# Conditioned denoiser: attention stages, four Mamba layers, feed-forwards, final cross attention

A Trainium2 kernel in raw Bass, and a series of changes to it. Each change is traced through the code, then its result is given.

`build` runs the entries of `STAGES` in order on one core, keeping the activations in `core.X` and joining the engines by counted semaphores. The `mamba` stage walks `LAYERS` times 24 chunks of 192 tokens as 96 steps, written as `Fori` loops over `l` and `half` with 12 unrolled steps. A step has 16 units: GpSimd builds `fed`, the Vector engine scans `da` and multiplies into `hc`, and the tensor engine sums `hc` into `ybank`; four units make up one of four row tiles, which `gate` then finishes. During step n the engines also prepare the following chunk into the other half of `x`, `z`, `dt`, `u` and `bc`. `unit_done`, `summed` and `gated` start with seeds made by the Vector engine, so that waits for slots never used yet are already met.

## The inputs

The reference program's inputs, by name, type and shape:

~~~text
x: float32 [8, 512, 256]
ctx_768: float32 [8, 64, 192]
L0_xattn_Wq1: float32 [256, 1024]
L0_xattn_Wk1: float32 [256, 1024]
L0_xattn_Wv1: float32 [256, 1024]
L0_xattn_Wo1: float32 [1024, 256]
L0_xattn_bo1: float32 [256]
L0_xattn_Wq2: float32 [256, 1024]
L0_xattn_Wk2: float32 [192, 1024]
L0_xattn_Wv2: float32 [192, 1024]
L0_xattn_Wo2: float32 [1024, 256]
L0_xattn_bo2: float32 [256]
L0_xattn_Wp: float32 [256, 2048]
L0_xattn_bp: float32 [2048]
L0_xattn_W2: float32 [1024, 256]
L0_xattn_b2: float32 [256]
L0_xattn_g1: float32 [256]
L0_xattn_be1: float32 [256]
L0_xattn_g2: float32 [256]
L0_xattn_be2: float32 [256]
L0_xattn_g3: float32 [256]
L0_xattn_be3: float32 [256]
L1_xattn_pre_w1: float32 [192, 256]
L1_xattn_pre_w2: float32 [256, 256]
L1_xattn_norm_w: float32 [4, 256]
L1_xattn_in_proj_w: float32 [4, 1024, 256]
L1_xattn_conv_w: float32 [4, 512, 4]
L1_xattn_conv_b: float32 [4, 512]
L1_xattn_x_proj_w: float32 [4, 48, 512]
L1_xattn_dt_proj_w: float32 [4, 512, 16]
L1_xattn_dt_proj_b: float32 [4, 512]
L1_xattn_A_log: float32 [4, 512, 16]
L1_xattn_D_param: float32 [4, 512]
L1_xattn_out_proj_w: float32 [4, 256, 512]
L1_xattn_final_norm_w: float32 [256]
L2_xattn_ln1_w: float32 [256]
L2_xattn_ln1_b: float32 [256]
L2_xattn_ln2_w: float32 [192]
L2_xattn_ln2_b: float32 [192]
L2_xattn_ln3_w: float32 [256]
L2_xattn_ln3_b: float32 [256]
L2_xattn_Wq: float32 [256, 256]
L2_xattn_Wkv: float32 [192, 512]
L2_xattn_Wproj: float32 [256, 256]
L2_xattn_bproj: float32 [256]
L2_xattn_W1: float32 [256, 1024]
L2_xattn_b1: float32 [1024]
L2_xattn_W2: float32 [1024, 256]
L2_xattn_b2: float32 [256]
L3_xattn_Wq: float32 [256, 256]
L3_xattn_bq: float32 [256]
L3_xattn_Wk: float32 [256, 192]
L3_xattn_bk: float32 [256]
L3_xattn_Wv: float32 [256, 192]
L3_xattn_bv: float32 [256]
L3_xattn_Wd: float32 [256, 256]
L3_xattn_bd: float32 [256]
L3_xattn_g_q: float32 [256]
L3_xattn_be_q: float32 [256]
L3_xattn_g_kv: float32 [192]
L3_xattn_be_kv: float32 [192]
~~~

## The kernel

This version passes the check below. Parts that the changes do not touch are left out, as marked.

~~~python
from contextlib import ExitStack
import concourse.bass as bass
from concourse import mybir
F32 = mybir.dt.float32
ALU = mybir.AluOpType
ACT = mybir.ActivationFunctionType
AX = mybir.AxisListType
P = 128
B, T, D, DC = 8, 512, 256, 192
PRE, S1 = 64, 576
KD = D // P
M = 64
H0, DH0 = 16, 64
INNER = H0 * DH0
HID = 4 * D
LAYERS, DI, DS, DTR, TAPS = 4, 512, 16, 16, 4
KI = DI // P
EPS = 1e-5
TC = 192
NCH = S1 // TC
CROWS = (P, DC - P)
VEC_SIZES = [
# ... lines 23 to 27 left out
VEC = {}
# ... lines 29 to 32 left out
NVEC = _at
class Count:
    def __init__(self, n=0):
        self.before, self.n = 0, n
    def __call__(self, ahead=0):
        return self.before + (self.n + ahead)
    def add(self, k=1):
        self.n += k
    def round(self, i, share, start=0):
        self.before, self.n = i * share + start, 0
class Core:
    def __init__(self, nc, ctx, dram):
        self.nc, self.ctx, self.dram = nc, ctx, dram
        sb = lambda name, shape: ctx.enter_context(nc.sbuf_tensor(name, shape, F32))
# ... lines 47 to 54 left out
        self.banks = ctx.enter_context(nc.psum_tensor("banks", [P, 8, 512], F32))
# ... lines 56 to 63 left out
    def sem(self, name):
        return self.ctx.enter_context(self.nc.semaphore(name))
    def v(self, name, j=0, n=1):
        at = VEC[name][0] + j
        return self.vec[:, at:at + n]
    def area(self, at, *shape):
        n = 1
        for s in shape:
            n *= s
        names = "abcd"[:len(shape)]
        view = self.work[:, at:at + n]
        if len(shape) > 1:
            view = view.rearrange(f"p ({' '.join(names)}) -> p {' '.join(names)}", **dict(zip(names[1:], shape[1:])))
        return view, at + n
def wview(core, side, at, rows, n):
    return core.weights[side][:, at:at + rows * n].rearrange("p (k n) -> p k n", k=rows)
class Lanes:
    def __init__(self, core, stage):
        self.v_full, self.v_free = core.sem(f"{stage}_v_full"), core.sem(f"{stage}_v_free")
        self.s_full, self.s_free = core.sem(f"{stage}_s_full"), core.sem(f"{stage}_s_free")
class Norm:
    def __init__(self, core, stage):
        self.squared = core.sem(f"{stage}_squared")
        self.rstd = core.sem(f"{stage}_rstd")
        self.scaled = core.sem(f"{stage}_scaled")
        self.ready = core.sem(f"{stage}_normed")
# ... lines 90 to 102 left out
def norm_pe(e, core, nm, ln, V, S, n, x, mean, squared, N):
    e.wait_ge(ln.v_free, V())
    for k, (r, ap) in enumerate(x):
        mm = e.matmul(core.lane_v[:, 0:N], mean[0:r, :], ap, start=(k == 0), stop=(k == len(x) - 1))
    mm.then_inc(ln.v_full, 1)
    V.add()
    e.wait_ge(ln.s_free, S())
    e.wait_ge(nm.squared, n + 1)
    for k, (r, _) in enumerate(x):
        mm = e.matmul(core.lane_s[:, 0:N], mean[0:r, :], squared[0:r, k, :], start=(k == 0), stop=(k == len(x) - 1))
    mm.then_inc(ln.s_full, 1)
    S.add()
# ... lines 115 to 141 left out
UNITS = 2
def self_attention(core):
# ... lines 144 to 165 left out
    V_SHARE, S_SHARE = 1 + 12 + 4 + 2, 1 + 12 + 4
    x_in = lambda b: [(P, core.X[:, k, b, PRE:S1]) for k in range(KD)]
    with core.nc.Block() as block:
        @block.sync
        def _(e):
            d = core.dram
            load_weights(e, core, 1, [(0, d["L0_xattn_Wq2"]), (2048, d["L0_xattn_Wk2"]), (4096, d["L0_xattn_Wv2"]),
                                      (6144, d["L0_xattn_Wo2"])])
        @block.tensor
        def _(e):
            V, S = Count(), Count()
# ... lines 177 to 245 left out
        def _(e):
            V, S = Count(), Count()
            e.wait_ge(core.loaded, LOADS)
            with e.Fori(0, B) as b:
# ... lines 250 to 252 left out
                for w in range(2):
                    for m in range(0, 8, 2):
                        e.wait_ge(ln.v_full, V(1))
                        if w == 0:
                            e.tensor_scalar(q[:, m, :], core.lane_v, DH0 ** -0.5, None, ALU.mult).then_inc(ln.v_free, 1)
                        else:
                            e.tensor_copy(k_[:, m, :], core.lane_v).then_inc(ln.v_free, 1)
                        V.add()
# ... lines 261 to 264 left out
                for h in range(H0 + 1):
# ... lines 266 to 277 left out
                    if h < H0:
                        for u in range(UNITS):
# ... lines 280 to 284 left out
                            for j in range(2):
                                last = e.tensor_scalar(probs[:, slot, j, :], probs[:, slot, j, :], rsum[:, slot, j:j + 1],
                                                       None, ALU.mult)
                            last.then_inc(p_ready, 1)
                    if h > 0 and g % 4 == 1:
# ... lines 290 to 299 left out
        def _(e):
            V, S = Count(), Count()
# ... lines 302 to 335 left out
def lanes_of(core, ln, V, S):
    return ((core.lane_v, ln.v_free, ln.v_full, V), (core.lane_s, ln.s_free, ln.s_full, S))
def norm_context(core, nth, g, be, out, squared, std):
    ln, nm = core.context_lanes, core.context_norm
    x = [(r, core.C[0:r, k, :]) for k, r in enumerate(CROWS)]
    N = B * M
# ... lines 342 to 344 left out
        def _(e):
            norm_pe(e, core, nm, ln, *counts(), nth, x, core.mean_c, squared, N)
        @block.vector
        def _(e):
            norm_dve(e, core, nm, ln, *counts(), nth, x, out, std, out, g, N)
        @block.scalar
        def _(e):
            norm_act(e, core, nm, ln, *counts(), nth, CROWS, out, squared, std, out, be, N)
def cross_attention(core, name, side, weights, heads, width, norm, bias, ctx_norm, prefetch):
# ... lines 354 to 371 left out
    if ctx_norm:
        context, at = core.area(at, 2, B * M)
        norm_context(core, 0, ctx_norm[0], ctx_norm[1], context, squared, std)
    else:
        context = core.C
    wq, wk, wv, wo = (wview(core, side, c, r, n) for c, r, n in weights)
# ... lines 378 to 387 left out
    V_GROUPS = inner // 512 if inner > 512 else 1
    v_cols = inner // V_GROUPS
    V_SHARE, S_SHARE = 1 + 1 + V_GROUPS + tiles + 2, 1 + tiles
    QT = T // P
    x_in = lambda b: [(P, core.X[:, k, b, PRE:S1]) for k in range(KD)]
    with core.nc.Block() as block:
        @block.sync
        def _(e):
            prefetch(e)
# ... lines 397 to 413 left out
        def _(e):
            V, S = Count(), Count()
# ... lines 416 to 483 left out
        def _(e):
            V, S = Count(), Count()
# ... lines 486 to 494 left out
            with e.Fori(0, B) as b:
# ... lines 496 to 512 left out
                for m in range(0, tiles, 2):
                    e.wait_ge(ln.v_full, V(1))
                    e.tensor_scalar(q[:, m, :], core.lane_v, width ** -0.5, None, ALU.mult).then_inc(ln.v_free, 1)
                    V.add()
                for i in range(QT + 2):
# ... lines 518 to 552 left out
        def _(e):
            V, S = Count(), Count()
# ... lines 555 to 575 left out
def cross_attention_0(core):
    d = core.dram
    cross_attention(core, "cross0", 1, [(0, 2, INNER), (2048, 2, INNER), (4096, 2, INNER), (6144, 8, D)], H0, DH0,
                    ("g2", "be2"), "bo2", None,
                    lambda e: load_weights(e, core, 0, [(0, d["L0_xattn_Wp"]), (4096, d["L0_xattn_W2"])]))
def feed_forward(core, name, side, w1, w2, norm, b1, b2, gated, prefetch):
# ... lines 582 to 590 left out
    V_SHARE, S_SHARE = (1 + 8 + 2, 1 + 8) if gated else (1 + 4 + 2, 1 + 4)
    x_in = lambda b: [(P, core.X[:, k, b, PRE:S1]) for k in range(KD)]
    if gated:
        groups = [g for m in range(8) for g in ((1, 8 + m), (0, m))]
    else:
        groups = [(m % 2, m) for m in range(8)]
    with core.nc.Block() as block:
        @block.sync
        def _(e):
            prefetch(e)
        @block.tensor
        def _(e):
            V, S = Count(), Count()
            e.wait_ge(core.w_loaded[side], core.w_count[side])
            with e.Fori(0, B) as b:
# ... lines 606 to 618 left out
                e.wait_ge(ln.s_free, S())
                if not gated:
                    e.wait_ge(gelu_done, 4 * b + 4)
                for m in range(KD):
# ... lines 623 to 628 left out
        def _(e):
            V, S = Count(), Count()
            with e.Fori(0, B) as b:
# ... lines 632 to 634 left out
                for which, m in groups:
# ... lines 636 to 638 left out
                    e.wait_ge(ln.v_full, V(1))
                    if gated:
                        e.wait_ge(ln.s_free, S())
                        e.scalar_tensor_tensor(out=hidden[:, m, :], in0=core.lane_v, scalar=core.v(b1, m), in1=gate[:, m % 2, :],
                                               op0=ALU.add, op1=ALU.mult).then_inc(ln.v_free, 1)
                    else:
                        e.tensor_scalar(hidden[:, m, :], core.lane_v, core.v(b1, m), None, ALU.add).then_inc(ln.v_free, 1)
                    V.add()
                for m in range(KD):
# ... lines 648 to 653 left out
        def _(e):
            V, S = Count(), Count()
            with e.Fori(0, B) as b:
# ... lines 657 to 659 left out
                for which, m in groups:
                    if which == 1:
                        e.wait_ge(ln.s_full, S(1))
                        if gated:
                            if m - 8 >= 2:
                                e.wait_ge(ln.v_free, V(-1))
                            to = gate[:, m % 2, :]
                        else:
                            to = hidden[:, m, :]
                        e.activation(to, core.lane_s, ACT.Gelu, bias=core.v(b1, m)).then_inc(ln.s_free, 1)
                        S.add()
                    else:
                        V.add()
                        if not gated:
                            e.wait_ge(ln.v_free, V())
                            e.activation(hidden[:, m, :], hidden[:, m, :], ACT.Gelu).then_inc(gelu_done, 1)
def feed_forward_0(core):
    d = core.dram
    feed_forward(core, "ff0", 0, wview(core, 0, 0, 2, 2048), wview(core, 0, 4096, 8, D), ("g3", "be3"), "bp", "b2_0", True,
                 lambda e: load_mamba(e, core, 0))
def cross_attention_2(core):
    cross_attention(core, "cross2", 0, [(0, 2, D), (512, 2, D), (1024, 2, D), (1536, 2, D)], 16, 16,
                    ("l1w", "l1b"), "bproj", ("l2w", "l2b"), lambda e: load_last(e, core))
def feed_forward_2(core):
    feed_forward(core, "ff2", 0, wview(core, 0, 2048, 2, HID), wview(core, 0, 4096, 8, D), ("l3w", "l3b"), "b1", "b2_2", False,
                 lambda e: None)
def load_second(e, core):
    d = core.dram
    kv = d["L2_xattn_Wkv"]
    load_weights(e, core, 0, [(0, d["L2_xattn_Wq"]), (512, kv[:, 0:D]), (1024, kv[:, D:2 * D]), (1536, d["L2_xattn_Wproj"]),
                              (2048, d["L2_xattn_W1"]), (4096, d["L2_xattn_W2"])])
def load_last(e, core):
    d = core.dram
    load_weights(e, core, 1, [(0, d["L3_Wq"]), (512, d["L3_Wk"]), (1024, d["L3_Wv"]), (1536, d["L3_Wd"])])
def last_attention(core):
# ... lines 695 to 719 left out
    V_SHARE, S_SHARE = 1 + 2 + 1 + 1 + 2, 1 + 1 + 1
    x_in = lambda b: [(P, core.X[:, k, b, PRE:S1]) for k in range(KD)]
    QT = T // P
    with core.nc.Block() as block:
        @block.gpsimd
        def _(e):
            with e.Fori(0, B) as b:
                e.wait_ge(ln.v_free, b * V_SHARE)
                for k, r in enumerate(CROWS):
                    own = context[0:r, k, bass.ts(b, M)]
                    last = e.tensor_tensor(ctx1[0:r, k, :], own, core.one[0:r, 0:1].to_broadcast([r, M]), ALU.mult)
                last.then_inc(ctx_ready, 1)
        @block.tensor
        def _(e):
            V, S = Count(), Count()
# ... lines 735 to 787 left out
        def _(e):
            V, S = Count(), Count()
            with e.Fori(0, B) as b:
# ... lines 791 to 794 left out
                for m in range(KD):
                    last = e.tensor_scalar(kT[:, m, :], core.lane_v[:, m * M:(m + 1) * M], core.v("bk", m), None, ALU.add)
                last.then_inc(ln.v_free, 1)
                V.add()
# ... lines 799 to 801 left out
                e.wait_ge(ln.v_full, V(1))
                e.tensor_scalar(q[:, 0, :], core.lane_v, core.v("bq", 0), None, ALU.add).then_inc(ln.v_free, 1)
                V.add()
                scores = core.banks[:, 0, 0:QT * M].rearrange("p (t m) -> p t m", t=QT)
# ... lines 806 to 817 left out
                e.wait_ge(ln.v_full, V(1))
                e.tensor_scalar(mixed[:, 0, :], core.lane_v, core.v("bv", 0), None, ALU.add).then_inc(ln.v_free, 1)
                V.add()
                for m in range(KD):
# ... lines 822 to 825 left out
                    V.add()
        @block.scalar
        def _(e):
            V, S = Count(), Count()
            with e.Fori(0, B) as b:
                V.round(b, V_SHARE)
                S.round(b, S_SHARE)
                norm_act(e, core, nm, ln, V, S, b, [P] * KD, centred, squared, std, normed, "beq", T)
                e.wait_ge(ln.s_full, S(1))
                e.activation(q[:, 1, :], core.lane_s, ACT.Identity, bias=core.v("bq", 1)).then_inc(ln.s_free, 1)
                S.add()
                e.wait_ge(shifted, b + 1)
                e.activation(probs, probs, ACT.Exp).then_inc(exp_done, 1)
                e.wait_ge(ln.s_full, S(1))
                e.activation(mixed[:, 1, :], core.lane_s, ACT.Identity, bias=core.v("bv", 1)).then_inc(ln.s_free, 1)
                S.add()
CHUNKS = B * NCH
STEPS = LAYERS * CHUNKS
BODY = 12
SET = BODY // 2
UN, US = 16, 4
CREDIT = 4
LW = {"norm": (0, 2), "conv_b": (2, 4), "conv_w": (6, 16), "dt_b": (22, 4), "D": (26, 4), "A_log": (30, 64)}
NLW = 94
W_LOADS = 5
FAR = 1e25
A_MAX = -1e-22
MW = (0, 2048, 2240, 2752, 3776)
def load_layer(e, core, side, layer, sem):
    d, w = core.dram, core.weights[1]
    o = [4096 * side + c for c in MW]
    view = lambda c, k, n: w[:, c:c + k * n].rearrange("p (k n) -> p k n", k=k)
    one = lambda a: a[bass.ds(layer, 1)].rearrange("l r n -> (l r) n")
    tiles = lambda a: one(a).rearrange("(k p) n -> p k n", p=P)
    e.dma_start(view(o[0], KD, 2 * DI), tiles(d["in_w"])).then_inc(sem, 16)
    e.dma_start(view(o[1], KI, 48), tiles(d["x_w"])).then_inc(sem, 16)
    e.dma_start(w[0:DTR, o[2]:o[2] + DI], one(d["dt_w"])).then_inc(sem, 16)
    e.dma_start(view(o[3], KI, D), tiles(d["out_w"])).then_inc(sem, 16)
    e.dma_start(w[:, o[4]:o[4] + NLW], one(d["layer_vec"])).then_inc(sem, 16)
def load_mamba(e, core, _):
    core.side_loaded = [core.sem("side0_loaded"), core.sem("side1_loaded")]
    for side in range(2):
        load_layer(e, core, side, 0, core.side_loaded[side])
# ... lines 869 to 874 left out
        def _(e):
            load_weights(e, core, 0, [(6144, core.dram["L1_xattn_pre_w1"]), (6656, core.dram["L1_xattn_pre_w2"])])
# ... lines 877 to 891 left out
        def _(e):
            for m in range(KD):
                e.wait_ge(ln.s_full, m + 1)
                e.activation(hidden[:, m, :], core.lane_s, ACT.Silu).then_inc(ln.s_free, 1)
        @block.vector
        def _(e):
            for m in range(KD):
                e.wait_ge(ln.v_full, m + 1)
                e.tensor_copy(core.X[:, m, :, 0:PRE], core.lane_v.rearrange("p (b t) -> p b t", b=B)).then_inc(ln.v_free, 1)
def mamba(core):
    at = 0
    bc, at = core.area(at, 2, 2 * DS, TC)
    x, at = core.area(at, 2, KI, TC)
    z, at = core.area(at, 2, KI, TC)
    u, at = core.area(at, 2, KI, TC)
    dt, at = core.area(at, 2, KI, TC + 1)
    t1, at = core.area(at, KI, TC)
    t2, at = core.area(at, KI, TC)
    t3, at = core.area(at, KI, TC)
    fed, at = core.area(at, 4, US, TC + 1)
    spread = core.weights[0]
    diag = spread[:, 0:4096].rearrange("p (s k j n) -> p s k j n", s=2, k=KI, j=TAPS)
    hc = spread[:, 4096:7168].rearrange("p (q s t) -> p q s t", q=4, s=US)
    raw = spread[:, 7168:7168 + KI * (TC + 3)].rearrange("p (k t) -> p k t", k=KI)
    normed, at = core.area(at, KD, TC)
    squared = t3[:, 0:KD, :]
    ones = core.one[:].unsqueeze(2).to_broadcast([P, KI, TC])
    tail = core.weights[1]
    rstd, xdbl = tail[:, 7966:7966 + TC], None
    xdbl, at = core.area(at, TC)
    state, at = core.area(at, KI, DS)
    decay, at = core.area(at, 2, KI * DS)
    banks = core.banks
    da = [banks[:, 2 * s:2 * s + 2, :].rearrange("p a n -> p (a n)")[:, 0:US * (TC + 1)] for s in range(2)]
# ... lines 926 to 931 left out
    for side in range(2):
        o = [4096 * side + c for c in MW]
        in_w.append(w[:, o[0]:o[0] + 2048].rearrange("p (k n) -> p k n", k=KD))
        x_w.append(w[:, o[1]:o[1] + 192].rearrange("p (k n) -> p k n", k=KI))
        dt_w.append(w[0:DTR, o[2]:o[2] + DI])
        out_w.append(w[:, o[3]:o[3] + 1024].rearrange("p (k n) -> p k n", k=KI))
        vecs.append(w[:, o[4]:o[4] + NLW])
    lv = lambda side, name, j: vecs[side][:, LW[name][0] + j:LW[name][0] + j + 1]
    ln = Lanes(core, "mamba")
    S = lambda name: core.sem(f"mamba_{name}")
# ... lines 942 to 945 left out
    carried = S("carried")
    silu_done = S("silu")
    bc_stored, bc_ready = S("bc_stored"), S("bc_ready")
    soft_abs, soft_exp, soft_ln = S("soft_abs"), S("soft_exp"), S("soft_ln")
    soft_one, soft_masked, soft_rest, soft_sum = S("soft_one"), S("soft_masked"), S("soft_rest"), S("soft_sum")
    dt_ready, u_ready = S("dt_ready"), S("u_ready")
    exp_done, fed_state, fed_ready = S("exp"), S("fed_state"), S("fed")
    scanned, unit_done, summed = S("scanned"), S("unit_done"), S("summed")
    y_full, y_skip, gated = S("y_full"), S("y_skip"), S("gated")
    scratch = core.nc.dram_tensor("mamba_bc", (2, 2 * DS, TC), F32, kind="Internal").ap()
    V_STEP, S_STEP = 5, 6
    v_after = lambda n, k: V_STEP * n + (4 + k)
    s_after = lambda n, k: S_STEP * n + (6 + k)
    unit = lambda n, i: n * UN + i
    at_start = lambda n: isinstance(n, int) and n < 0
    def at_step(l, half, j):
        n = (l * 2 + half) * BODY + j
        return n, j % 2, j // SET, half * 4 + j // NCH, j % NCH
    def following(l, half, j):
        if j < BODY - 1:
            return at_step(l, half, j + 1)[1:]
        return 0, 0, 4 - half * 4, 0
    def preceding(l, half, j):
        if j > 0:
            return at_step(l, half, j - 1)[1:]
        return 1, 1, 7 - half * 4, NCH - 1
    X = lambda b, c: core.X[:, :, b, c * TC:(c + 1) * TC]
    def prepare_pe(e, n, p, side, b, c):
        def mean():
            e.wait_ge(ln.s_free, s_after(n, 0))
            e.wait_ge(squared_ready, n + 2)
            for k in range(KD):
                mm = e.matmul(core.lane_s[:, 0:TC], core.mean_d[:], squared[:, k, :], start=(k == 0), stop=(k == KD - 1))
            mm.then_inc(ln.s_full, 1)
        def project(which, m0, free, full, count, lane):
            def go():
                e.wait_ge(free, count)
                e.wait_ge(normed_ready, n + 2)
                for m in range(2):
                    for k in range(KD):
                        f = which * DI + (m0 + m) * P
                        mm = e.matmul(lane[:, m, :], in_w[side][:, k, f:f + P], normed[:, k, :], start=(k == 0), stop=(k == KD - 1))
                mm.then_inc(full, 1)
            return go
        def convolve(m0):
            def go():
                if m0 == 0:
                    e.wait_ge(ln.v_free, v_after(n, 3))
                e.wait_ge(ln.s_free, s_after(n, 3 + m0 // 2))
                for m in range(2):
                    for j in range(TAPS):
                        mm = e.matmul(lane_s2[:, m, :], diag[:, side, m0 + m, j, :], raw[:, m0 + m, j:j + TC],
                                      start=(j == 0), stop=(j == TAPS - 1))
                mm.then_inc(ln.s_full, 1)
            return go
        def project_x():
            e.wait_ge(silu_done, n + 2)
            e.wait_ge(ln.s_free, s_after(n, 5))
            for k in range(KI):
                mm = e.matmul(core.lane_s[0:48, 0:TC], x_w[side][:, k, :], x[:, p, k, :], start=(k == 0), stop=(k == KI - 1))
            mm.then_inc(ln.s_full, 1)
        def project_dt(m0):
            def go():
                if m0 == 0:
                    e.wait_ge(ln.s_free, s_after(n, 6))
                e.wait_ge(ln.v_free, v_after(n, 3 + m0 // 2))
                for m in range(2):
                    mm = e.matmul(lane_v2[:, m, :], dt_w[side][:, (m0 + m) * P:(m0 + m + 1) * P], xdbl[0:DTR, :], start=True, stop=True)
                mm.then_inc(ln.v_full, 1)
            return go
        return {
            1: [mean],
            3: [project(0, 0, ln.v_free, ln.v_full, v_after(n, 1), lane_v2), project(1, 0, ln.s_free, ln.s_full, s_after(n, 1), lane_s2)],
            4: [project(0, 2, ln.v_free, ln.v_full, v_after(n, 2), lane_v2), project(1, 2, ln.s_free, ln.s_full, s_after(n, 2), lane_s2)],
            6: [convolve(0)], 7: [convolve(2)], 9: [project_x], 10: [project_dt(0)], 11: [project_dt(2)],
        }
    def prepare_act(e, n, p, side, b, c):
        def square():
            e.wait_ge(soft_sum, n + 1)
            e.activation(squared, X(b, c), ACT.Square).then_inc(squared_ready, 1)
        def inverse_root():
            e.wait_ge(ln.s_full, s_after(n, 1))
            e.activation(rstd, core.lane_s[:, 0:TC], ACT.Ln, bias=core.eps[:]).then_inc(ln.s_free, 1)
            e.wait_ge(ln.s_free, s_after(n, 1))
            e.activation(rstd, rstd, ACT.Exp, scale=-0.5).then_inc(rstd_ready, 1)
        def copy_z(m0):
            def go():
                if m0 == 0:
                    e.wait_ge(gated, CREDIT + KI * n)
                e.wait_ge(ln.s_full, s_after(n, 2 + m0 // 2))
                e.activation(z[:, p, m0:m0 + 2, :], lane_s2, ACT.Copy).then_inc(ln.s_free, 1)
            return go
        def copy_x(m0):
            def go():
                e.wait_ge(ln.s_full, s_after(n, 4 + m0 // 2))
                for m in range(2):
                    last = e.activation(x[:, p, m0 + m, :], lane_s2[:, m, :], ACT.Identity, bias=lv(side, "conv_b", m0 + m))
                last.then_inc(ln.s_free, 1)
            return go
        def silu():
            e.wait_ge(ln.s_free, s_after(n, 5))
            e.activation(z[:, p], z[:, p], ACT.Silu)
            e.activation(x[:, p], x[:, p], ACT.Silu).then_inc(silu_done, 1)
        def copy_xdbl():
            e.wait_ge(ln.s_full, s_after(n, 6))
            e.wait_ge(bc_stored, 16 * (n + 1))
            e.activation(xdbl[0:48, :], core.lane_s[0:48, 0:TC], ACT.Copy).then_inc(ln.s_free, 1)
        def softplus():
            e.wait_ge(ln.v_free, v_after(n, 5))
            e.activation(t1, dt[:, p, :, 1:], ACT.Abs).then_inc(soft_abs, 1)
            e.wait_ge(soft_abs, n + 2)
            e.activation(t1, t1, ACT.Exp, scale=-1.0).then_inc(soft_exp, 1)
            e.wait_ge(soft_exp, n + 2)
            e.wait_ge(dt_ready, n + 1)
            e.activation(t2, t1, ACT.Ln, bias=1.0).then_inc(soft_ln, 1)
        return {0: [square], 2: [inverse_root], 3: [copy_z(0)], 4: [copy_z(2)], 6: [copy_x(0)], 7: [copy_x(2), silu],
                9: [copy_xdbl], 12: [softplus]}
    def prepare_dve(e, n, p, side, b, c):
        def scale():
            e.wait_ge(rstd_ready, n + 2)
            for k in range(KD):
                last = e.scalar_tensor_tensor(out=normed[:, k, :], in0=core.X[:, k, b, c * TC:(c + 1) * TC],
                                              scalar=lv(side, "norm", k), in1=rstd, op0=ALU.mult, op1=ALU.mult)
            last.then_inc(normed_ready, 1)
        def carry():
            if not at_start(n):
                e.wait_ge(ln.s_free, s_after(n - 1, 5))
            if c == 0:
                e.memset(raw[:, :, 0:3], 0.0).then_inc(carried, 1)
            else:
                e.tensor_copy(raw[:, :, 0:3], raw[:, :, TC:TC + 3]).then_inc(carried, 1)
            e.wait_ge(carried, n + 2)
        def copy_raw(m0):
            def go():
                e.wait_ge(ln.v_full, v_after(n, 2 + m0 // 2))
                e.tensor_copy(raw[:, m0:m0 + 2, 3:], lane_v2).then_inc(ln.v_free, 1)
            return go
        def bias_dt(m0):
            def go():
                e.wait_ge(ln.v_full, v_after(n, 4 + m0 // 2))
                for m in range(2):
                    last = e.tensor_scalar(dt[:, p, m0 + m, 1:], lane_v2[:, m, :], lv(side, "dt_b", m0 + m), None, ALU.add)
                last.then_inc(ln.v_free, 1)
            return go
        return {2: [scale], 3: [carry, copy_raw(0)], 4: [copy_raw(2)], 10: [bias_dt(0)], 11: [bias_dt(2)],
                14: [lambda: log_where_above_1(e, n)]}
    def finish_dt(e, n, p):
        e.wait_ge(soft_sum, n + 2)
        e.scalar_tensor_tensor(out=dt[:, p, :, 1:], in0=dt[:, p, :, 1:], scalar=0.0, in1=t2, op0=ALU.max, op1=ALU.add).then_inc(dt_ready, 1)
        e.wait_ge(dt_ready, n + 2)
        e.wait_ge(silu_done, n + 2)
        e.tensor_tensor(u[:, p], dt[:, p, :, 1:], x[:, p], ALU.mult).then_inc(u_ready, 1)
    def log_where_above_1(e, n):
        e.wait_ge(soft_one, 2 * n + 4)
        e.wait_ge(soft_ln, n + 2)
        e.scalar_tensor_tensor(out=t2, in0=t3, scalar=0.0, in1=t2, op0=ALU.is_gt, op1=ALU.mult).then_inc(soft_masked, 1)
    def prepare_pool(e, n):
        def one():
            e.wait_ge(soft_exp, n + 2)
            e.tensor_tensor(t3, t1, ones, ALU.add).then_inc(soft_one, 1)
            e.wait_ge(soft_one, 2 * n + 3)
            e.tensor_tensor(t3, t3, ones, ALU.subtract).then_inc(soft_one, 1)
        def rest():
            e.wait_ge(soft_masked, n + 2)
            e.tensor_tensor(t3, t1, t3, ALU.subtract).then_inc(soft_rest, 1)
            e.wait_ge(soft_rest, n + 2)
            e.tensor_tensor(t2, t2, t3, ALU.add).then_inc(soft_sum, 1)
        return {13: [one], 14: [rest]}
    def prepare_sp(e, n, p):
        e.wait_ge(ln.s_free, s_after(n, 6))
        e.wait_ge(bc_ready, 16 * (n + 1))
        e.dma_start(scratch[p], xdbl[DTR:DTR + 2 * DS, :]).then_inc(bc_stored, 16)
        e.wait_ge(bc_stored, 16 * (n + 2))
        if not at_start(n):
            e.wait_ge(unit_done, CREDIT + unit(n, 0))
        e.dma_start(bc[:, p], scratch[p].partition_broadcast(P)).then_inc(bc_ready, 16)
    def side_act(e, m, side, loads):
        e.wait_ge(core.side_loaded[side], loads)
        e.wait_ge(side_ready, 2 * m)
        e.activation(decay[:, side, :], vecs[side][:, LW["A_log"][0]:LW["A_log"][0] + KI * DS], ACT.Exp).then_inc(a_exp, 1)
    def side_dve(e, m, side, loads):
        e.wait_ge(core.side_loaded[side], loads)
        for k in range(KI):
            for j in range(TAPS):
                last = e.tensor_scalar(diag[:, side, k, j, :], core.ident[:], lv(side, "conv_w", TAPS * k + j), None, ALU.mult)
        last.then_inc(side_ready, 1)
        e.wait_ge(a_exp, m + 1)
        e.tensor_scalar(decay[:, side, :], decay[:, side, :], -1.0, A_MAX, ALU.mult, ALU.min).then_inc(side_ready, 1)
    def project_out(e, n, p, side):
        e.wait_ge(gated, KI * n + KI)
        e.wait_ge(ln.v_free, v_after(n, 0))
        for m in range(KD):
            for k in range(KI):
                mm = e.matmul(lane_v2[:, m, :], out_w[side][:, k, m * P:(m + 1) * P], x[:, p, k, :], start=(k == 0), stop=(k == KI - 1))
        mm.then_inc(ln.v_full, 1)
    def residual(e, n, b, c):
        e.wait_ge(ln.v_full, v_after(n, 1))
        e.tensor_tensor(X(b, c), X(b, c), lane_v2, ALU.add).then_inc(ln.v_free, 1)
    def all_pieces(pieces):
        for i in sorted(pieces):
            for piece in pieces[i]:
                piece()
    LAST = STEPS - 1
    with core.nc.Block() as block:
# ... lines 1150 to 1165 left out
            for side in range(2):
                e.wait_ge(core.side_loaded[side], (2 * LAYERS + 1) * 16 * W_LOADS)
        @block.tensor
        def _(e):
            e.wait_ge(side_ready, 2)
            all_pieces(prepare_pe(e, -1, 0, 0, 0, 0))
            with e.Fori(0, LAYERS) as l:
                with e.Fori(0, 2) as half:
                    for j in range(BODY):
                        n, p, side, b, c = at_step(l, half, j)
                        pieces = prepare_pe(e, n, *following(l, half, j))
                        for i in range(UN):
                            if i == 1:
                                pp, ps, _, _ = preceding(l, half, j)
                                project_out(e, n, pp, ps)
                                if j % SET == SET - 1:
                                    e.wait_ge(side_ready, 2 * ((l * 2 + half) * 2 + j // SET + 2))
                            for piece in pieces.get(i, []):
                                piece()
                            k, q = i // 4, i % 4
                            if q == 0:
                                e.wait_ge(gated, KI * n + (CREDIT + k - 1))
                            e.wait_ge(unit_done, CREDIT + unit(n, i) + 1)
                            for s in range(US):
                                mm = e.matmul(ybank[k % 2], core.ident[:], hc[:, q, s, :], start=(q == 0 and s == 0),
                                              stop=(q == 3 and s == US - 1))
                            mm.then_inc(summed, 1)
            project_out(e, STEPS, 1, 1)
        @block.vector
        def _(e):
            e.memset(state, 0.0).then_inc(set_up, 1)
            e.memset(x[:, 1], 0.0).then_inc(set_up, 1)
            for p in range(2):
                e.memset(dt[:, p, :, 0:1], FAR).then_inc(set_up, 1)
            scrap = t2[:, 0, 0:16]
            for i in range(CREDIT):
                e.memset(scrap[:, i:i + 1], 0.0).then_inc(unit_done, 1)
                e.memset(scrap[:, i + 4:i + 5], 0.0).then_inc(summed, 1)
                e.memset(scrap[:, i + 8:i + 9], 0.0).then_inc(gated, 1)
            side_dve(e, 0, 0, 16 * W_LOADS)
            all_pieces(prepare_dve(e, -1, 0, 0, 0, 0))
            finish_dt(e, -1, 0)
            with e.Fori(0, LAYERS) as l:
                with e.Fori(0, 2) as half:
                    for j in range(BODY):
                        n, p, side, b, c = at_step(l, half, j)
                        fp, fside, fb, fc = following(l, half, j)
                        pieces = prepare_dve(e, n, fp, fside, fb, fc)
                        def gate(k):
                            e.wait_ge(summed, CREDIT + unit(n, 4 * k + 4))
                            e.scalar_tensor_tensor(out=x[:, p, k, :], in0=x[:, p, k, :], scalar=lv(side, "D", k), in1=ybank[k % 2],
                                                   op0=ALU.mult, op1=ALU.add).then_inc(y_skip, 1)
                            e.wait_ge(y_skip, KI * n + (k + 1))
                            e.tensor_tensor(x[:, p, k, :], x[:, p, k, :], z[:, p, k, :], ALU.mult).then_inc(gated, 1)
                        for i in range(UN):
                            k, q = i // 4, i % 4
                            if i == 1:
                                _, _, pb, pc = preceding(l, half, j)
                                residual(e, n, pb, pc)
                                if j % SET == SET - 1:
                                    m = (l * 2 + half) * 2 + j // SET + 1
                                    side_dve(e, m, fside, (l * 2 + half + 2) * (16 * W_LOADS))
                            for piece in pieces.get(i, []):
                                piece()
                            e.wait_ge(exp_done, unit(n, i) + 1)
                            e.wait_ge(fed_ready, unit(n, i) + 1)
                            e.tensor_tensor_scan(da[i % 2], da[i % 2], fed[:, q].rearrange("p s t -> p (s t)"), 0.0,
                                                 ALU.mult, ALU.add).then_inc(scanned, 1)
                            e.wait_ge(scanned, unit(n, i) + 1)
                            keep = state[:, k, q * US:(q + 1) * US]
                            if c < NCH - 1:
                                e.tensor_copy(keep, da4[i % 2][:, :, TC])
                            else:
                                e.memset(keep, 0.0)
                            e.wait_ge(summed, CREDIT + unit(n, i) - 3)
                            e.tensor_tensor(hc[:, q], da4[i % 2][:, :, 1:], bc[:, p, DS + q * US:DS + (q + 1) * US, :],
                                            ALU.mult).then_inc(unit_done, 1)
                            if i in (5, 9, 13):
                                gate(i // 4 - 1)
                        finish_dt(e, n, fp)
                        gate(3)
            residual(e, STEPS, B - 1, NCH - 1)
        @block.scalar
        def _(e):
# ... lines 1250 to 1252 left out
            with e.Fori(0, LAYERS) as l:
                with e.Fori(0, 2) as half:
                    for j in range(BODY):
# ... lines 1256 to 1258 left out
                        if j % SET == 0:
                            e.wait_ge(side_ready, 2 * ((l * 2 + half) * 2 + j // SET + 1))
                        for i in range(UN):
                            k, q = i // 4, i % 4
                            if i == 0:
                                e.wait_ge(dt_ready, n + 1)
                            e.wait_ge(unit_done, CREDIT + unit(n, i) - 1)
                            for s in range(US):
                                f = k * DS + q * US + s
# ... lines 1268 to 1275 left out
        def _(e):
            all_pieces(prepare_pool(e, -1))
            with e.Fori(0, LAYERS) as l:
                with e.Fori(0, 2) as half:
                    for j in range(BODY):
# ... lines 1281 to 1283 left out
                        e.wait_ge(u_ready, n + 1)
                        for i in range(UN):
                            k, q = i // 4, i % 4
                            e.wait_ge(unit_done, CREDIT + unit(n, i) - 3)
                            kept = state[:, k, q * US:(q + 1) * US]
                            e.tensor_tensor(fed[:, q, :, 0], kept, core.one[:, 0:US], ALU.mult)
# ... lines 1290 to 1301 left out
        def _(e):
            load_second(e, core)
        @block.tensor
        def _(e):
            with e.Fori(0, B) as b:
                e.wait_ge(squared_ready, b + 1)
                e.wait_ge(s_free, b)
                for k in range(KD):
                    mm = e.matmul(core.lane_s, core.mean_d[:], squared[:, k, :], start=(k == 0), stop=(k == KD - 1))
                mm.then_inc(s_full, 1)
        @block.scalar
        def _(e):
            with e.Fori(0, B) as b:
                e.wait_ge(s_full, b)
                e.activation(squared, core.X[:, :, b, PRE:S1], ACT.Square).then_inc(squared_ready, 1)
                e.wait_ge(s_full, b + 1)
                e.wait_ge(scaled, b)
                e.activation(std, core.lane_s, ACT.Sqrt, bias=core.eps[:]).then_inc(s_free, 1)
        @block.vector
        def _(e):
            with e.Fori(0, B) as b:
                e.wait_ge(s_free, b + 1)
                e.reciprocal(std, std).then_inc(inverted, 1)
                e.wait_ge(inverted, b + 1)
                for k in range(KD):
                    x = core.X[:, k, b, PRE:S1]
                    last = e.scalar_tensor_tensor(out=x, in0=x, scalar=core.v("final", k), in1=std, op0=ALU.mult, op1=ALU.mult)
                last.then_inc(scaled, 1)
CONSTS = 6
LOADS = 16 * 5
# ... lines 1332 to 1336 left out
        def _(e):
            e.dma_start(core.vec[:], d["vec"]).then_inc(core.loaded, 16)
            for k in range(KD):
                e.dma_start(core.X[:, k, :, PRE:S1], d["xT"][k * P:(k + 1) * P]).then_inc(core.loaded, 16)
            load_weights(e, core, 0, [(0, d["L0_xattn_Wq1"]), (2048, d["L0_xattn_Wk1"]), (4096, d["L0_xattn_Wv1"]),
                                      (6144, d["L0_xattn_Wo1"])])
            e.dma_start(core.C[:, 0, :], d["ctxT"][0:P]).then_inc(core.loaded, 16)
            e.dma_start(core.C[0:DC - P, 1, :], d["ctxT"][P:DC]).then_inc(core.loaded, 16)
        @block.gpsimd
        def _(e):
            e.memset(core.mean_d[:], 1.0 / D).then_inc(c_ready, 1)
            e.memset(core.mean_c[:], 1.0 / DC).then_inc(c_ready, 1)
            e.memset(core.eps[:], EPS).then_inc(c_ready, 1)
            e.memset(core.ident[:], 0.0).then_inc(c_ready, 1)
            e.memset(core.one[:], 1.0).then_inc(c_ready, 1)
            e.wait_ge(c_ready, 5)
            e.affine_select(out=core.ident[:], in_=core.ident[:], compare_op=ALU.not_equal, fill=1.0, base=0,
                            pattern=[[-1, P]], channel_multiplier=1).then_inc(c_ready, 1)
def finish(core, out):
    stored = core.sem("stored")
    with core.nc.Block() as block:
        @block.sync
        def _(e):
            for k in range(KD):
                e.dma_start(out[k * P:(k + 1) * P], core.X[:, k, :, PRE:S1]).then_inc(stored, 16)
            e.wait_ge(stored, 16 * KD)
STAGES = [self_attention, cross_attention_0, feed_forward_0, prepend, mamba, final_norm, cross_attention_2, feed_forward_2,
          last_attention]
def build(nc, dram, out):
    with ExitStack() as ctx:
        core = Core(nc, ctx, dram)
        start(core)
        for stage in STAGES:
            stage(core)
        finish(core, out)
def layouts(i):
    import numpy as np
    cols = lambda a, w=P: np.asarray(a).reshape(-1, w).T
    def tall(a):
        return np.concatenate([np.asarray(a), np.zeros(2 * P - DC, np.float32)]).reshape(2, P).T
    g = lambda n: np.asarray(i[n])
    def per_layer(a):
        return a.reshape(LAYERS, -1, P, a.shape[-1]).transpose(0, 2, 1, 3).reshape(LAYERS, P, -1)
    layer_parts = {
        "norm": per_layer(g("L1_xattn_norm_w")[..., None]), "conv_b": per_layer(g("L1_xattn_conv_b")[..., None]),
        "conv_w": per_layer(g("L1_xattn_conv_w")), "dt_b": per_layer(g("L1_xattn_dt_proj_b")[..., None]),
        "D": per_layer(g("L1_xattn_D_param")[..., None]), "A_log": per_layer(g("L1_xattn_A_log")),
    }
    parts = {
# ... lines 1386 to 1404 left out
    for n in ["L0_xattn_" + w for w in ("Wq1", "Wk1", "Wv1", "Wo1", "Wq2", "Wk2", "Wv2", "Wo2", "Wp", "W2")] + \
            ["L1_xattn_pre_w1", "L1_xattn_pre_w2"] + ["L2_xattn_" + w for w in ("Wq", "Wkv", "Wproj", "W1", "W2")]:
        a[n] = g(n)
    return {n: np.ascontiguousarray(x) for n, x in a.items()}
def kernel(**inputs):
    import concourse.bacc as bacc
    from concourse.bass_utils import run_bass_kernel_spmd
    nc = bacc.Bacc("TRN2", target_bir_lowering=False, num_devices=1)
    arrays = layouts(inputs)
    dram = {n: nc.dram_tensor(f"in_{n}", a.shape, F32, kind="ExternalInput").ap() for n, a in arrays.items()}
    out = nc.dram_tensor("out_T", (D, B, T), F32, kind="ExternalOutput").ap()
    build(nc, dram, out)
    r = run_bass_kernel_spmd(nc, [{f"in_{n}": a for n, a in arrays.items()}], core_ids=[0])
    return r.results[0]["out_T"].transpose(1, 2, 0)
~~~

## The check

Each version is built for the chip and then run in the instruction-level simulator with its race detector on. The run must end, and the outputs must be finite and agree with the reference within bounds. A version can fail by a data race (a PSUM bank conflict among them), a semaphore race, a deadlock, NaN or inf, wrong values, a read of memory that it has not written, or a refusal by the build. The simulator fills memory that was never written with NaN and refuses most reads of bytes that still belong to an earlier tile.

## Change 1, to the kernel above

~~~diff
--- before.py
+++ after.py
@@ -1197,11 +1197,12 @@
             e.memset(x[:, 1], 0.0).then_inc(set_up, 1)
             for p in range(2):
                 e.memset(dt[:, p, :, 0:1], FAR).then_inc(set_up, 1)
-            scrap = t2[:, 0, 0:16]
+            scrap = t2[:, 0, :]
             for i in range(CREDIT):
-                e.memset(scrap[:, i:i + 1], 0.0).then_inc(unit_done, 1)
-                e.memset(scrap[:, i + 4:i + 5], 0.0).then_inc(summed, 1)
-                e.memset(scrap[:, i + 8:i + 9], 0.0).then_inc(gated, 1)
+                e.memset(scrap[:, 4 * i:4 * i + 1], 0.0).then_inc(unit_done, 1)
+                e.memset(scrap[:, 4 * i + 1:4 * i + 2], 0.0).then_inc(summed, 1)
+                if i < KI:
+                    e.memset(scrap[:, 4 * i + 2:4 * i + 3], 0.0).then_inc(gated, 1)
             side_dve(e, 0, 0, 16 * W_LOADS)
             all_pieces(prepare_dve(e, -1, 0, 0, 0, 0))
             finish_dt(e, -1, 0)
~~~

The change widens `scrap` to the whole row `t2[:, 0, :]`, gives each seeding round its own group of four columns, and limits the seeds of `gated` to `i < KI`. Two things are to be checked: whether `unit_done`, `summed` and `gated` each start with the count that their waits assume, and whether the seeding writes to `t2` stay inside the row and are ordered before its later writers.

`KI` is `DI // P`, which is 4, and `CREDIT` is 4, so `i < KI` holds in every round and each semaphore gets 4 seeds. `project_out` waits for `gated` at `KI * n + KI`: 4 seeds and the 4n gates of earlier steps. The `hc` product waits for `summed` at `CREDIT + unit(n, i) - 3`, so the sum four units back is finished. The tensor engine waits for `unit_done` at `CREDIT + unit(n, i) + 1`, exactly one past the seeds for unit 0. All three starting counts match their waits.

The largest column written is 4 * 3 + 2 = 14, and `t2[:, 0, :]` has `TC` = 192. The next writer of `t2` is `softplus`, which for n = -1 first waits for `ln.v_free` at 4, the count that `bias_dt(2)` completes. `bias_dt(2)` sits behind the seeds on the Vector queue, a strict FIFO, with the 16 `diag` products of `side_dve` between. The increment of `bias_dt(2)` fires when that op completes, and so covers the seeds issued before it on that queue. `softplus` then overwrites all of `t2`.

Verdict: it passes the check.

Result: the version passed the check.

## Change 2, on top of change 1

~~~diff
--- before.py
+++ after.py
@@ -844,7 +844,7 @@
 BODY = 12
 SET = BODY // 2
 UN, US = 16, 4
-CREDIT = 4
+CREDIT = UN
 LW = {"norm": (0, 2), "conv_b": (2, 4), "conv_w": (6, 16), "dt_b": (22, 4), "D": (26, 4), "A_log": (30, 64)}
 NLW = 94
 W_LOADS = 5
@@ -964,11 +964,11 @@
     def following(l, half, j):
         if j < BODY - 1:
             return at_step(l, half, j + 1)[1:]
-        return 0, 0, 4 - half * 4, 0
+        return 0, 0, half * -4 + 4, 0
     def preceding(l, half, j):
         if j > 0:
             return at_step(l, half, j - 1)[1:]
-        return 1, 1, 7 - half * 4, NCH - 1
+        return 1, 1, half * -4 + 7, NCH - 1
     X = lambda b, c: core.X[:, :, b, c * TC:(c + 1) * TC]
     def prepare_pe(e, n, p, side, b, c):
         def mean():
@@ -1031,7 +1031,7 @@
         def copy_z(m0):
             def go():
                 if m0 == 0:
-                    e.wait_ge(gated, CREDIT + KI * n)
+                    e.wait_ge(gated, KI * n + KI)
                 e.wait_ge(ln.s_full, s_after(n, 2 + m0 // 2))
                 e.activation(z[:, p, m0:m0 + 2, :], lane_s2, ACT.Copy).then_inc(ln.s_free, 1)
             return go
@@ -1117,7 +1117,7 @@
         e.dma_start(scratch[p], xdbl[DTR:DTR + 2 * DS, :]).then_inc(bc_stored, 16)
         e.wait_ge(bc_stored, 16 * (n + 2))
         if not at_start(n):
-            e.wait_ge(unit_done, CREDIT + unit(n, 0))
+            e.wait_ge(unit_done, (n + 1) * CREDIT)
         e.dma_start(bc[:, p], scratch[p].partition_broadcast(P)).then_inc(bc_ready, 16)
     def side_act(e, m, side, loads):
         e.wait_ge(core.side_loaded[side], loads)
@@ -1184,7 +1184,7 @@
                                 piece()
                             k, q = i // 4, i % 4
                             if q == 0:
-                                e.wait_ge(gated, KI * n + (CREDIT + k - 1))
+                                e.wait_ge(gated, KI * n + (KI + k - 1))
                             e.wait_ge(unit_done, CREDIT + unit(n, i) + 1)
                             for s in range(US):
                                 mm = e.matmul(ybank[k % 2], core.ident[:], hc[:, q, s, :], start=(q == 0 and s == 0),
~~~

The change sets `CREDIT` to `UN`, bases the printed `gated` waits on `KI`, writes the `unit_done` target in `prepare_sp` as `(n + 1) * CREDIT`, and reorders two batch expressions. Two things are to be checked: whether each wait on `gated` counts from its `KI` seeds, and whether each wait on `unit_done` and `summed` still names the same unit with `CREDIT` seeds.

The seeding loop now runs 16 rounds, yet `if i < KI` still gives `gated` 4 seeds. `copy_z` waits at `KI * n + KI`, meaning 4 seeds and 4n gates, so every `gate` of step n - 1, which read the `z[:, p]` being replaced, has finished. The tensor engine waits at 4n + 3 + k, meaning 4n + k - 1 gates, which covers the gate two tiles back on `ybank[k % 2]`. `project_out` already counts from `KI`. Each `gated` wait agrees with 4 seeds.

`unit_done` and `summed` get 16 seeds each, in columns up to 4 * 15 + 1 = 61 of 192. Their printed waits name `CREDIT`: `CREDIT + unit(n, i) + 1`, `- 1` and `- 3`, and `CREDIT + unit(n, 4 * k + 4)`. Seeds and targets all rise by 12, so each names the same unit. In `prepare_sp`, `(n + 1) * CREDIT` is 16 + 16n, which equals `CREDIT + unit(n, 0)`. The batch expressions give 4, 0 and 7, 3 for `half` 0 and 1 in either form.

Verdict: it passes the check.

Result: the version passed the check.

## Change 3, on top of change 2

~~~diff
--- before.py
+++ after.py
@@ -1031,7 +1031,7 @@
         def copy_z(m0):
             def go():
                 if m0 == 0:
-                    e.wait_ge(gated, KI * n + KI)
+                    e.wait_ge(gated, CREDIT + KI * n)
                 e.wait_ge(ln.s_full, s_after(n, 2 + m0 // 2))
                 e.activation(z[:, p, m0:m0 + 2, :], lane_s2, ACT.Copy).then_inc(ln.s_free, 1)
             return go
~~~

The change makes `copy_z` wait for `gated` to reach `CREDIT + KI * n` in place of `KI * n + KI`, with `CREDIT` equal to `UN`. Two things are to be checked: whether the earlier reads of `z[:, p]` by `gate` are finished when `copy_z` overwrites it, and whether `gated` can reach that target without a `gate` that itself needs the waiting copy.

`gate` reads `z[:, p, k, :]` and adds one to `gated`. The copy in step n replaces the half that step n - 1 used, whose gates bring `gated` to 4 seeds plus 4n. The new target, 16 + 4n, is larger, so no earlier read of `z` can still be open.

`if i < KI` leaves `gated` at 4 seeds, and gates are issued only inside the `Fori` loops. For the first chunk n is -1, so `copy_z(0)` waits on ACT for 16 - 4 = 12 with 4 present. ACT has raised `ln.s_free` only once, in `inverse_root`. On the tensor engine `project(1, 2, ...)` waits for `ln.s_free` at `s_after(-1, 2)` = 2, which `copy_z(0)` would supply, so `project_dt(0)` behind it is never issued. `ln.v_full` therefore stays at 2, from the two `project(0, ...)` pieces. DVE waits in `bias_dt(0)` for `v_after(-1, 4)` = 3 and never enters the loop that holds `gate`. ACT waits for DVE, DVE for the tensor engine, and the tensor engine for ACT.

Verdict: it deadlocks.

Result: the version deadlocked.

~~~text
DeadlockException: Deadlock detected!
simulate(): machine quiescent with 13 timeline(s) still parked — deadlock:
  Core 0: ACT waits for DVE, DVE waits for PE, PE waits for ACT.
  The program has branches, so an instruction said to be still to come may never run.
  Core 0: ACT is stuck at I-9245 (EventSemaphore, just before kernel.py:1036): mamba_gated (Sem196) is 4 and must be >= 12. DVE I-6183 (TensorTensor, kernel.py:1220) would add 1, but comes 67 instructions after I-6021, where DVE is stuck; 47 more instructions would add to it.
  Core 0: DVE is stuck at I-6021 (TensorScalarPtr, kernel.py:1087): mamba_v_full (Sem164) is 2 and must be >= 3. PE I-3166 (Matmult, kernel.py:1013) would add 1, but come
~~~

## Change 4, on top of change 2

~~~diff
--- before.py
+++ after.py
@@ -1112,6 +1112,7 @@
             e.tensor_tensor(t2, t2, t3, ALU.add).then_inc(soft_sum, 1)
         return {13: [one], 14: [rest]}
     def prepare_sp(e, n, p):
+        before = None if at_start(n) else e.snap(CREDIT + unit(n, 0))
         e.wait_ge(ln.s_free, s_after(n, 6))
         e.wait_ge(bc_ready, 16 * (n + 1))
         e.dma_start(scratch[p], xdbl[DTR:DTR + 2 * DS, :]).then_inc(bc_stored, 16)
@@ -1184,7 +1185,7 @@
                                 piece()
                             k, q = i // 4, i % 4
                             if q == 0:
-                                e.wait_ge(gated, KI * n + (KI + k - 1))
+                                e.wait_ge(gated, KI * n + (CREDIT + k - 1))
                             e.wait_ge(unit_done, CREDIT + unit(n, i) + 1)
                             for s in range(US):
                                 mm = e.matmul(ybank[k % 2], core.ident[:], hc[:, q, s, :], start=(q == 0 and s == 0),
~~~

The change adds a snapped value `before` in `prepare_sp`, which no wait uses, and bases the tensor engine's `gated` wait at `q == 0` on `CREDIT` instead of `KI`. Two things are to be checked: whether `gated` can reach `KI * n + (CREDIT + k - 1)` before the sums into `ybank` that later gates need, and whether the added `e.snap` leaves the waits and transfers in `prepare_sp` unaffected.

`gated` has 4 seeds, since `if i < KI` bounds them, while `CREDIT` is 16. At step 0, unit 0, the tensor engine has k = 0 and waits for 0 + (16 + 0 - 1) = 15, so 11 gates must come first. This wait stands ahead of every sum into `ybank` and ahead of `project_out`, which the tensor engine issues at `i == 1`.

On DVE, `gate(0)` of step 0 is called at `i` = 5. Before that, at `i == 1`, `residual` waits for `ln.v_full` at `v_after(0, 1)` = 5. The preparation for n = -1 raised it to 4, twice from `project(0, ...)` and twice from `project_dt`, and the fifth increment belongs to the `project_out` that is held back. DVE cannot reach a gate, and even `gate(0)` would need `summed` at 16 + 4, four sums from the same blocked engine. `gated` stays at 4.

The added `e.snap` computes 16 + 16n into `before`, which nothing reads. It touches no semaphore or buffer, and the wait below still uses `(n + 1) * CREDIT`. The tensor engine and DVE wait for each other in step 0.

Verdict: it deadlocks.

Result: the version deadlocked.

~~~text
DeadlockException: Deadlock detected!
simulate(): machine quiescent with 10 timeline(s) still parked — deadlock:
  Core 0: PE waits for DVE, DVE waits for PE.
  The program has branches, so an instruction said to be still to come may never run.
  Core 0: PE is stuck at I-13878 (FusedRegOps, just before kernel.py:1191): mamba_gated (Sem196) is 4 and must be >= 15. DVE I-6207 (TensorTensor, kernel.py:1221) would add 1, but comes 46 instructions after I-13929, where DVE is stuck; 47 more instructions would add to it.
  Core 0: DVE is stuck at I-13929 (FusedRegOps, just before kernel.py:1144): mamba_v_full (Sem164) is 4 and must be >= 5. PE I-3215 (Matmult, kernel.py:1140) would add 1, but comes 14 instructions after I-13878, where PE is stuck; 60 more instructions would add to it.
[cut]
~~~
